# A change to a kernel

A Trainium2 kernel in raw Bass. Each change is traced through the code before it is run; then its result is given, and at the end why.

## The inputs

The reference program's inputs, by name, type and shape:

~~~text
x: float32 [4, 512, 1024]
ctx_4096: float32 [4, 64, 1024]
mask_BxS2_ik0: int32 [4, 64]
L0_xattn_lora_B: float32 [8, 1024, 64]
L0_xattn_router_W: float32 [8, 1024]
L0_xattn_router_b: float32 [8]
L1_xattn_Wq: float32 [1024, 1024]
L1_xattn_bq: float32 [1024]
L1_xattn_Wk: float32 [1024, 1024]
L1_xattn_bk: float32 [1024]
L1_xattn_Wv: float32 [1024, 1024]
L1_xattn_bv: float32 [1024]
L1_xattn_Wo: float32 [1024, 1024]
L1_xattn_bo: float32 [1024]
L1_xattn_ln_g: float32 [1024]
L1_xattn_ln_b: float32 [1024]
~~~

## The kernel

This version passes the check below. Parts that the changes do not touch are left out, as marked.

~~~python
from contextlib import ExitStack
import concourse.bass as bass
from concourse import mybir
F32 = mybir.dt.float32
F32R = mybir.dt.float32r
I32 = mybir.dt.int32
U8 = mybir.dt.uint8
ALU = mybir.AluOpType
ACT = mybir.ActivationFunctionType
AX_X = mybir.AxisListType.X
P = 128
NB = 4
TOK = 512
# ... lines 14 to 16 left out
KC = H // P
# ... lines 18 to 50 left out
AT_X = AT_B + 32768
AT_U = AT_X + 16384
# ... lines 53 to 87 left out
    out += [("route", 0), ("keys", 5)] + split("K", 7) + split("B", 0) + [("weigh", 0)] + split("B", 1) + [("keys", 6)] + split("B", 2, 3)
    out += [("keys", 7), ("keys_out",), ("expand", 0)] + split("V", 0, 1) + [("values", 0)] + split("V", 2)
    for c in range(KC - 1):
        out += up(0, c, split("V", c + 3) if c + 3 < KC else split("Q", c + 3 - KC)) + [("values", c + 1)]
    out += [("values_out",)] + up(0, 7, split("Q", 5, 4))
    beside = {0: {0: [("mask_in",)],
                  1: [("last_low", 0)] + split("Q", 6, 7) + [("flush", 0, 6), ("key_parts", 0)], 2: [("flush", 0, 7), ("key_parts", 1)],
                  3: split("Q", 2) + [("mask",), ("key_parts", 2)], 4: split("Q", 3) + tokens(1, 0, 1, 2),
                  5: [("key_parts", 3)] + tokens(1, 3, 4, 5), 6: tokens(1, 6, 7) + [("route", 1), ("weigh", 1)]}}
    for i in range(1, NB):
        beside[i] = {n: [("last_low", i)] * (n == 1) + [("flush", i, 5 + n)] * (n in (1, 2)) for n in range(KC)}
        if i < NB - 1:
            beside[i][1] += tokens(i + 1, 0, 1, 2)
            beside[i][2] += tokens(i + 1, 3, 4, 5)
            beside[i][3] += tokens(i + 1, 6, 7) + [("route", i + 1), ("weigh", i + 1)]
            beside[i][5] += [("expand", i + 1)]
            for n in range(KC - 1):
                beside[i][n] += [("output_weight", KC * (i - 1) + n)]
    for i in range(NB):
        for n, k in enumerate(Q_FIRST if i == 0 else range(KC)):
            out += [("query", i, 0, k)] + beside[i].get(n, [])
            if i == NB - 1 and n == 1:
                return out
        out += leave(i, 0, 0) + leave(i, 0, 1)
        if 0 < i < NB - 1:
            out += [("output_weight", KC * i - 1)]
        late = 1 if i == 0 else 0
        for k in range(KC - 1):
            out += [("query", i, 1, k)]
            if k == 0 and i == 0:
                out += [("expand", 1), ("output_weight_in",)]
            if k >= late:
                out += up(i + 1, k - late)
        held = out.pop()
        out += [("query", i, 1, KC - 1)] + leave(i, 1, 0) + [held]
        if late:
            out += up(i + 1, KC - 2, leave(i, 1, 1))
        else:
            out += leave(i, 1, 1)
        out += up(i + 1, KC - 1)
def second_phase():
    last = NB - 1
    left = {s: [("query", last, 0, s + 2)] for s in range(6)}
    left[0] += [("flush", last, KC - 1)]
    left[4] += [("exit_high", last, 0, 0)]
    left[5] += [("exit_low", last, 0, 0)] + leave(last, 0, 1)
    for n in range(8):
        pair, k = n // 4, n % 4
        left[6 + n] = [("pair", pair, 2 * k), ("pair", pair, 2 * k + 1)] + ([("pair_out", pair)] if k == 3 else [])
    out = []
    for s in range(STEPS):
        out += left.get(s, []) + [("step", s)]
    return out
def run(stages):
    for what, *index in first_phase() + [("zero",)] + second_phase():
        if what in stages:
            stages[what](*index)
def exits(i, g, part):
    order = (2, 3, 0, 1) if (i, g) == (NB - 1, 0) else (0, 1, 2, 3)
# ... lines 147 to 152 stand in the diff
def output_group(s):
    p, c = s // KC, s % KC
    return (4 * (p - 1), c % 2) if c >= 6 else (4 * (p - 2) + 1 + c // 2, c % 2)
def xattn_kernel(nc, xT, ctxT, mask, BT, rW, rb, WqT, WkT, WvT, biases, WoT, ln_g, ln_b, out):
    x_v = xT.rearrange("b (k p) t -> b k p t", p=P)
    w_v = {n: w.rearrange("(k p) n -> k p n", p=P) for n, w in
           (("Q", WqT), ("K", WkT), ("V", WvT), ("O", WoT), ("B", BT))}
    ctx_v = ctxT.rearrange("(k p) v -> p k v", p=P)
    h_d = nc.dram_tensor("h_rows", (NB, TOK, H), F32, kind="Internal").ap()
    q_d = nc.dram_tensor("q_cols", (NB, KC, P, 2, TOK), F32, kind="Internal").ap()
    k_d = nc.dram_tensor("keys", (2, NB, P, KC, V), F32, kind="Internal").ap()
    v_d = nc.dram_tensor("values", (2, NB * V, H), F32, kind="Internal").ap()
    o_d = nc.dram_tensor("output_weights", (2, KC, P, H), F32, kind="Internal").ap()
    h_blocks = h_d.rearrange("b (t p) (a j n) -> b a j p t n", p=B, a=P // B, n=2 * B)
    h_tiles = h_d.rearrange("b (t p) n -> (b t) p n", p=P)
    v_heads = v_d.rearrange("l (b v) (c g s d) -> l b g s v c d", v=V, g=2, s=2, d=HD)
    out_v = out.rearrange("b (t p) n -> (b t) p n", p=P)
    with ExitStack() as ctx:
        def sb(name, shape, dt=F32):
            return ctx.enter_context(nc.sbuf_tensor(name, shape, dt))
        def at(name, shape, offset, dt=F32):
            return nc.alloc_sbuf_tensor_at(name, shape, dt, offset=offset)
        def sem(name):
            return ctx.enter_context(nc.semaphore(name))
        ident = sb("ident", [P, P])
        bias_c = sb("bias_c", [P, 4, KC])
        bq_c, bk_c, bv_c, bo_c = (bias_c[:, k, :] for k in range(4))
        rw_c = sb("rw_c", [P, KC, NR])
        eps_c = sb("eps_c", [P, 1])
        mask_f = sb("mask_f", [P, NB, V])
        n_set = sb("n_set", [P, NB])
        n_inv = sb("n_inv", [P, NB])
        rb_b = sb("rb_b", [P, NR])
        lg_max = sb("lg_max", [P, BLOCKS])
        lg_sum = sb("lg_sum", [P, BLOCKS])
        lg_inv = sb("lg_inv", [P, BLOCKS])
        choose = sb("choose", [P, P], F32R)
        s_min = [sb(f"s_min{k}", [P, TU * HPC]) for k in range(2)]
        s_sum = [sb(f"s_sum{k}", [P, TU * HPC]) for k in range(2)]
        s_inv = [sb(f"s_inv{k}", [P, TU * HPC]) for k in range(2)]
        stats = sb("stats", [P, 2, 6])
        last_stats = sb("last_stats", [P, 4, 6])
        mv = sb("mv", [P, 2])
        log_var = sb("log_var", [P, 1])
        guess = sb("guess", [P, 1])
        nudge = sb("nudge", [P, 1])
        rstd = sb("rstd", [P, 1])
        offset = sb("offset", [P, 1])
        assert nc.sbuf_base <= BASE
        w_hi = at("w_hi", [P, KC, H], AT_W_HI, F32R)
        w_lo = at("w_lo", [P, KC, H], AT_W_LO, F32R)
        act_hi = at("act_hi", [P, KC, TOK], AT_ACT, F32R)
        act_lo = at("act_lo", [P, KC, TOK], AT_ACT + 16384, F32R)
        b_hi = at("b_hi", [P, RC, H], AT_B, F32R)
        b_lo = at("b_lo", [P, RC, H], AT_B + 16384, F32R)
        x_sb = at("x_sb", [P, KC, TOK], AT_X)
        u_hi = at("u_hi", [P, RC, TOK], AT_U, F32R)
        u_lo = at("u_lo", [P, RC, TOK], AT_U + 8192, F32R)
        u_f = [at(f"u_f{k}", [P, TOK], AT_U_SB + 2048 * k) for k in range(2)]
        x_hi = [at(f"x_hi{k}", [P, TOK], AT_U + 4096 * k, F32R) for k in range(3)]
        x_lo = [at(f"x_lo{k}", [P, TOK], AT_U + 4096 * k + 2048, F32R) for k in range(3)]
# ... lines 214 to 219 left out
        w_turned = at("w_turned", [P, TOK], AT_U_SB)
        bound = [at(f"bound{k}", [P, TOK], AT_SIGN + 2048 * k) for k in range(2)]
        finite = [at(f"finite{k}", [P, TOK], AT_FINITE + 512 * k, U8) for k in range(2)]
        h_t = [at(f"h_t{k}", [P, TOK], AT_H_T + 2048 * k) for k in range(3)]
        hn_sb = [at(f"hn_sb{k}", [P, BLOCKS, 2, B], AT_HN + 4096 * k) for k in range(2)]
        q_sb = [at(f"q_sb{k}", [P, 2, TOK], AT_QS + 4096 * k if k < 2 else AT_STAGE + 4096 * k, F32R) for k in range(4)]
        stage = [at(f"stage{k}", [P, H], AT_STAGE + 4096 * k if k < 4 else AT_QS + 4096 * (k - 4)) for k in range(6)]
        a_w = [at("a_w0", [P, KC, P], AT_A_RHS, F32R), at("a_w1", [P, KC, P], AT_SIGN + 4096, F32R)]
        a_sum = at("a_sum", [P, KC, R], AT_U_SB)
        ctx_t = at("ctx_t", [P, KC, NB * V], AT_U)
        ctx_hi = at("ctx_hi", [P, KC, NB * V], AT_W_HI + 3 * 4096, F32R)
        ctx_lo = at("ctx_lo", [P, KC, NB * V], AT_W_LO + 3 * 4096, F32R)
        kv_sb = [at(f"kv_sb{k}", [P, 2, HALF], (AT_W_HI, AT_W_LO)[k % 2] + (2 + k // 2) * 4096, F32R) for k in range(4)]
        k_full = at("k_full", [P, NB, KC, V], AT_QS)
        k_lo = at("k_lo", [P, NB, KC, V], AT_QS, F32R)
        k_hi = [at(f"k_hi{k}", [P, KC, V], AT_WO_SB + 2048 * (k % 2), F32R) for k in range(NB)]
        mask_i = at("mask_i", [P, NB * V], AT_U_SB, I32)
        wo_raw = [at(f"wo_raw{k}", [P, HALF], AT_STAGE + 2048 * k) for k in range(2)]
        wo_sb = [at(f"wo_sb{k}", [P, 2, HALF], (AT_STAGE + 4096, AT_WO_SB)[k], F32R) for k in range(2)]
        kbd = [at(f"kbd{n}", [P, HPC, KC, V], AT_B + 8192 * k, F32R) for k, n in enumerate(("_hi", "_lo"))]
        vbd = at("vbd", [P, KC, 2, P], AT_B + 16384, F32R)
        cx_raw = [at(f"cx_raw{k}", [P, 2, U], AT_B + 24576 + 2048 * k) for k in range(2)]
        cx_sum = [at(f"cx_sum{k}", [P, U], AT_B + 28672 + 1024 * k) for k in range(2)]
        ctx_at = (AT_X, AT_ACT)
        cx_hi = [at(f"cx_hi{u}", [P, KC, U], ctx_at[u], F32R) for u in range(2)]
        cx_lo = [at(f"cx_lo{u}", [P, KC, U], ctx_at[u] + 8192, F32R) for u in range(2)]
        s_sb = [at(f"s_sb{k}", [P, TU * HPC, V], AT_U + 2048 * k) for k in range(4)]
        p_hi = [at(f"p_hi{k}", [P, 2, U], AT_U + 8192 + 2048 * k, F32R) for k in range(2)]
        p_lo = [at(f"p_lo{k}", [P, 2, U], AT_U + 12288 + 2048 * k, F32R) for k in range(2)]
        qb = [at(f"qb{k}", [P, 2, U], AT_U_SB + 2048 * k, F32R) for k in range(4)]
        wo_at = [(AT_STAGE, AT_STAGE + 4096), (AT_SIGN + 4096, AT_FINITE)] + [
            (AT_W_HI + 4096 * k, AT_W_LO + 4096 * k) for k in range(6)]
        wo_hi = [at(f"wo_hi{k}", [P, H], wo_at[k][0], F32R) for k in range(KC)]
        wo_lo = [at(f"wo_lo{k}", [P, H], wo_at[k][1], F32R) for k in range(KC)]
        z_sb = [at(f"z_sb{k}", [P, H], (AT_W_HI, AT_W_LO)[k // 2] + 4096 * (6 + k % 2)) for k in range(4)]
        g_b = at("g_b", [P, H], AT_QS)
        lb_b = at("lb_b", [P, H], AT_QS + 4096)
        ps = ctx.enter_context(nc.psum_tensor("ps", [P, 8, 512], F32))
        ps_q = [ps[:, k, :] for k in range(4)]
        ps_k = [ps[:, c // 2, c % 2 * U:(c % 2 + 1) * U] for c in range(KC)]
        ps_up = [ps[:, 4, :], ps[:, 5, :]]
        ps_u = [ps[:, k, :] for k in (4, 6, 7, 5)]
        ps_a = ps[:, 7, :]
        ps_v = [ps[:, k, :].rearrange("p (g n) -> p g n", g=2) for k in range(2)]
        ps_o = [ps[:, 2, :], ps[:, 3, :]]
        ps_s = [ps[:, 4, :], ps[:, 5, :]]
        ps_t = [ps[:, 6, :].rearrange("p (g n) -> p g n", g=2), ps[:, 7, :].rearrange("p (g n) -> p g n", g=2)]
        ident_set, ident_ready, warm_set = sem("ident_set"), sem("ident_ready"), sem("warm_set")
        small_in, mask_in = sem("small_in"), sem("mask_in")
        x_in = [sem(f"x_in{c}") for c in range(KC)]
        rw_in, rb_in = sem("rw_in"), sem("rb_in")
        ctx_in = [sem(f"ctx_in{k}") for k in range(len(CTX_PARTS))]
        stage_in = [sem(f"stage_in{k}") for k in range(6)]
        half_in = [[sem(f"half_in{n}{half}") for half in range(2)] for n in range(HALVED)]
        half_hi, half_lo = sem("half_hi"), sem("half_lo")
        stage_hi, stage_lo = sem("stage_hi"), sem("stage_lo")
        ctxhi_done, ctxlo_done, a_step, mask_step = sem("ctxhi_done"), sem("ctxlo_done"), sem("a_step"), sem("mask_step")
        k_mm, k_bank, k_copied, v_mm = sem("k_mm"), sem("k_bank"), sem("k_copied"), sem("v_mm")
        khi_done, klo_done, k_stored = sem("khi_done"), sem("klo_done"), sem("k_stored")
# ... lines 279 to 285 stand in the diff
        bound_ready, edge_ready, h_ready = sem("bound_ready"), sem("edge_ready"), sem("h_ready")
        hhi_done, hlo_done = sem("hhi_done"), sem("hlo_done")
        h_shifted, hn_copied = sem("h_shifted"), sem("hn_copied")
        hn_stored = [sem(f"hn_stored{k}") for k in range(2)]
        block_mm, q_mm, qhi_done, q_copied = sem("block_mm"), sem("q_mm"), sem("qhi_done"), sem("q_copied")
        q_stored = [sem(f"q_stored{k}") for k in range(4)]
        wo_raw_in = [sem(f"wo_raw_in{k}") for k in range(2)]
        wohi_done, wolo_done = sem("wohi_done"), sem("wolo_done")
        wo_stored = [sem(f"wo_stored{k}") for k in range(2)]
        slot_free = sem("slot_free")
        zeroed, gain_in = sem("zeroed"), sem("gain_in")
        k_in = [sem(f"k_in{k}") for k in range(2)]
        v_in = [sem(f"v_in{k}") for k in range(2)]
        q_in = [sem(f"q_in{k}") for k in range(4)]
        wo_in = [sem(f"wo_in{k}") for k in range(KC)]
        s_mm, s_scaled, min_done = sem("s_mm"), sem("s_scaled"), sem("min_done")
        exp_done, inv_done, p_ready = sem("exp_done"), sem("inv_done"), sem("p_ready")
        sub_done, sum_done = sem("sub_done"), sem("sum_done")
        pt_mm, phi_done, plo_done = sem("pt_mm"), sem("phi_done"), sem("plo_done")
        pv_mm, cx_copied, cx_summed = sem("pv_mm"), sem("cx_copied"), sem("cx_summed")
        chi_done, clo_done = sem("chi_done"), sem("clo_done")
        o_mm, z_ready, bn_done, ag_done = sem("o_mm"), sem("z_ready"), sem("bn_done"), sem("ag_done")
        log_done, guess_done, nudge_done = sem("log_done"), sem("guess_done"), sem("nudge_done")
        rstd_done, offset_done, norm_done = sem("rstd_done"), sem("offset_done"), sem("norm_done")
        gain_done, out_ready = sem("gain_done"), sem("out_ready")
        last_gain, last_out = sem("last_gain"), sem("last_out")
        res_in = [sem(f"res_in{k}") for k in range(4)]
        out_stored = [sem(f"out_stored{k}") for k in range(4)]
        ALL = NB * KC
        ROUTE = 16
        def split_part(both, n):
            what, k = SEQ[n]
            return both["B"][:, k, :] if what == "B" else both["W"][:, slot_of(what, k), :]
        def tile_at(s, c_tile, shift):
            return 2 * (s // KC - shift) + c_tile
        block = ctx.enter_context(nc.Block())
        @block.sync
        def _(sp):
            def load_weight(n):
                what, k = SEQ[n]
                if n >= 6:
                    sp.wait_ge(stage_lo, BEHIND.index(n) + 1)
                sp.dma_start(stage[LANDS[n]][:], w_v[what][k]).then_inc(stage_in[LANDS[n]], 16)
            def load_behind(n):
                if BEHIND[n] is not None:
                    load_weight(BEHIND[n])
            def load_half(n, half):
                cols = slice(half * HALF, (half + 1) * HALF)
                sp.dma_start(stage[n][:, cols], w_v["K"][n][:, cols]).then_inc(half_in[n][half], 16)
            def load_x(i, c):
                sp.dma_start(x_sb[:, c, :], x_v[i, c]).then_inc(x_in[c], 16)
            def load_context(part):
                sp.dma_start(ctx_t[:, CTX_PARTS[part], :], ctx_v[:, CTX_PARTS[part], :]).then_inc(ctx_in[part], 16)
            load_half(0, 0)
            load_context(0)
            load_half(0, 1)
            for n in range(1, HALVED):
                if n < HALVED - 1:
                    load_context(n)
# ... lines 345 to 502 left out
                 "flush": flush, "exit_low": exit_low, "pair_out": pair_out, "output_weight_in": output_weight_in,
                 "output_weight": output_weight, "zero": zero, "step": step})
            for k in range(4):
                sp.wait_ge(out_stored[k], 16 * TILES // 4 + (16 if k == 3 else 0))
        @block.tensor
        def _(pe):
            def three(dst, pairs, first=True, last=True):
                n = len(pairs)
                for j, (lh, ll, rh, rl) in enumerate(pairs):
                    pe.matmul(dst, lh, rh, start=(first and j == 0), stop=False)
                    pe.matmul(dst, lh, rl, start=False, stop=False)
                    mm = pe.matmul(dst, ll, rh, start=False, stop=(last and j == n - 1))
                return mm
            pe.wait_ge(warm_set, 1)
            for n in range(WARM):
                pe.matmul(ps_up[0], act_hi[:, 0, 0:P], act_hi[:, 0, :], start=True, stop=True)
            def keys(k):
                slot = slot_of("K", k)
                def weight(w, c):
                    return w[:, slot, c * P:(c + 1) * P]
                if k == 0:
                    pe.wait_ge(ctxhi_done, 1)
                if k in (1, 2, 4):
                    pe.wait_ge(ctxlo_done, {1: 2, 2: 3, 4: 4}[k])
                for side in range(2):
                    chunks = range(4 * side, 4 * side + 4)
                    if k == 0:
                        pe.wait_ge((half_hi, stage_hi)[side], 1)
                        for c in chunks:
                            pe.matmul(ps_k[c], weight(w_hi, c), ctx_hi[:, 0, :], start=(c % 2 == 0), stop=False)
                        pe.wait_ge(ctxlo_done, 1)
                    if k < HALVED:
                        pe.wait_ge((half_lo, stage_lo)[side], k + 1)
                    elif side == 0:
                        pe.wait_ge(stage_lo, PLACE["K", k] + 1)
                    for c in chunks:
                        if k:
                            pe.matmul(ps_k[c], weight(w_hi, c), ctx_hi[:, k, :], start=False, stop=False)
                        pe.matmul(ps_k[c], weight(w_hi, c), ctx_lo[:, k, :], start=False, stop=False)
                        closes = k == KC - 1 and c % 2 == 1
                        mm = pe.matmul(ps_k[c], weight(w_lo, c), ctx_hi[:, k, :], start=False, stop=closes)
                        if closes:
                            mm.then_inc(k_bank, 1)
                if k < KC - 1:
                    mm.then_inc(k_mm, 1)
            def values(k):
                slot = slot_of("V", k)
                pe.wait_ge(stage_lo, PLACE["V", k] + 1)
                for g in range(4):
                    t, cols = g // 2, slice(g % 2 * HALF, (g % 2 + 1) * HALF)
                    if k == 0:
                        pe.wait_ge(k_copied, 2 * g + 2)
                    rows = slice(t * P, (t + 1) * P)
                    mm = three(ps_q[g], [(ctx_hi[:, k, rows], ctx_lo[:, k, rows], w_hi[:, slot, cols], w_lo[:, slot, cols])],
                               first=(k == 0), last=(k == KC - 1))
                mm.then_inc(v_mm, 1)
            def tokens(i, k):
                x_h, x_l = x_hi[k % 3][:], x_lo[k % 3][:]
                if k == 0:
# ... lines 562 to 568 stand in the diff
            def expand(i):
                if i == 0:
                    pe.wait_ge(choose_ready, 2 * RC)
                pe.wait_ge(w_ready, i + 1)
                wait(pe, t_ready, KC * i)
                for j in range(RC):
                    rows = slice(B * j, B * j + 4)
                    pe.matmul(ps_u[j], choose[rows, :], w_rows[rows, :], start=True, stop=True).then_inc(w_mm, 1)
            def update(i, c):
                m = KC * i + c
                if m == 0:
                    pe.wait_ge(stage_lo, PLACE["B", RC - 1] + 1)
                wait(pe, t_ready, m - 1)
                cols = slice(c * P, (c + 1) * P)
                for j in range(RC):
                    if c == 0:
                        pe.wait_ge(ulo_done, RC * i + j + 1)
                    mm = three(ps_up[c % 2], [(b_hi[:, j, cols], b_lo[:, j, cols], u_hi[:, j, :], u_lo[:, j, :])],
                               first=(j == 0), last=(j == RC - 1))
                mm.then_inc(up_mm, 1)
            def query(i, g, k):
                if i == 0 and g == 0:
                    pe.wait_ge(stage_lo, PLACE["Q", k] + 1)
                    first, last = k == Q_FIRST[0], k == Q_FIRST[-1]
                else:
                    first, last = k == 0, k == KC - 1
                if g == 0:
                    pe.wait_ge(hlo_done, KC * i + k + 1)
                for _, j in exits(i, g, 0) + exits(i, g, 1) if last else enumerate(range(4)):
                    if first:
                        if i == 0 and g == 0:
                            pe.wait_ge(vlo_done, j + 1)
                        else:
                            pe.wait_ge(q_copied, KC * i + 4 * g + j - 3)
                    cols = slice((4 * g + j) * P, (4 * g + j + 1) * P)
                    mm = three(ps_q[j], [(w_hi[:, k, cols], w_lo[:, k, cols], act_hi[:, k, :], act_lo[:, k, :])],
                               first=first, last=last)
                    if last:
                        mm.then_inc(q_mm, 1)
                if not last:
                    mm.then_inc(block_mm, 1)
            def pair(n, k):
                for j in range(2):
                    c = 4 + 2 * n + j
                    if k == 0:
                        pe.wait_ge(q_copied, ALL - (8 if n == 0 else 4) + j + 1)
                    cols = slice(c * P, (c + 1) * P)
                    mm = three(ps_q[2 + j], [(w_hi[:, k, cols], w_lo[:, k, cols], act_hi[:, k, :], act_lo[:, k, :])],
                               first=(k == 0), last=(k == KC - 1))
                    if k == KC - 1:
                        mm.then_inc(q_mm, 1)
                if n == 1 and k < KC - 1:
                    mm.then_inc(slot_free, 1)
            def scores(n):
                b, c = n // 16, n % KC
                pe.wait_ge(q_in[n % 4], 16 * (n // 4 + 1))
                if b == 0 or c < 4:
                    pe.wait_ge(k_in[0], 128 * (b + 1))
                else:
# ... lines 628 to 685 left out
                    p_transposed(s - 5)
                o, part = output_group(s)
                if o == GROUPS - 1:
                    last_projection(part)
                elif live(o, GROUPS):
                    projection(o, part)
                if live(s - 6, CHUNKS):
                    context(s - 6)
            run({"keys": keys, "values": values, "tokens": tokens, "expand": expand, "update": update,
                 "query": query, "pair": pair, "step": step})
        @block.vector
        def _(dve):
            dve.memset(act_hi[:, 0, :].bitcast(F32), 0.0).then_inc(warm_set, 1)
            def context_in(part):
                ks = CTX_PARTS[part]
                dve.wait_ge(ctxhi_done, part + 1)
                dve.tensor_tensor(ctx_lo[:, ks, :], ctx_t[:, ks, :], ctx_hi[:, ks, :], ALU.subtract).then_inc(ctxlo_done, 1)
            def adapter():
                for n in range(3):
                    if n >= 1:
                        dve.wait_ge(a_step, n)
                    dve.tensor_tensor(a_sum[:], ctx_t[:, :, 0:R] if n == 0 else a_sum[:],
                                      ctx_t[:, :, (n + 1) * R:(n + 2) * R], ALU.add).then_inc(a_step, 1)
                dve.wait_ge(a_step, 3)
                dve.tensor_copy(a_w[0][:, :, 0:R], a_sum[:]).then_inc(a_step, 1)
                dve.wait_ge(rw_in, 16)
                dve.tensor_copy(a_w[0][:, :, R + LOW:P], rw_c[:]).then_inc(a_step, 1)
                dve.wait_ge(a_step, 5)
                dve.wait_ge(a_clear, 1)
                dve.tensor_tensor(a_w[0][:, :, R:R + LOW], a_sum[:, :, 0:LOW], a_w[0][:, :, 0:LOW], ALU.subtract).then_inc(a_step, 1)
                dve.tensor_tensor(a_w[1][:, :, LOW:R], a_sum[:, :, LOW:R], a_w[0][:, :, LOW:R], ALU.subtract).then_inc(a_step, 1)
                dve.tensor_tensor(a_w[1][:, :, R + LOW:P], rw_c[:], a_w[0][:, :, R + LOW:P], ALU.subtract).then_inc(a_step, 1)
            def half(n, side):
                cols = slice(side * HALF, (side + 1) * HALF)
                s = slot_of("K", n)
                dve.wait_ge((half_hi, stage_hi)[side], n + 1)
                dve.tensor_tensor(w_lo[:, s, cols], stage[n][:, cols], w_hi[:, s, cols], ALU.subtract).then_inc((half_lo, stage_lo)[side], 1)
            def split(n):
                dve.wait_ge(stage_hi, n + 1)
                dve.tensor_tensor(split_part({"B": b_lo, "W": w_lo}, n), stage[LANDS[n]][:],
                                  split_part({"B": b_hi, "W": w_hi}, n), ALU.subtract).then_inc(stage_lo, 1)
            def key_parts(b):
                dve.wait_ge(khi_done, b + 1)
                dve.tensor_tensor(k_lo[:, b, :, :], k_full[:, b, :, :], k_hi[b][:], ALU.subtract).then_inc(klo_done, 1)
            def values_out():
                for g in range(4):
                    dve.wait_ge(vhi_done, g + 1)
                    dve.tensor_tensor(kv_sb[g][:, 1, :], ps_q[g], kv_sb[g][:, 0, :], ALU.subtract).then_inc(vlo_done, 1)
            def mask_addend():
                flat = mask_f[:].rearrange("p b v -> p (b v)")
                dve.wait_ge(mask_in, 16)
                dve.tensor_scalar(flat, mask_i[:], 0.0, None, ALU.not_equal).then_inc(mask_step, 1)
                dve.wait_ge(mask_step, 1)
                dve.tensor_reduce(n_set[:], mask_f[:], AX_X, ALU.add).then_inc(mask_step, 1)
                dve.wait_ge(mask_step, 2)
                dve.reciprocal(n_inv[:], n_set[:]).then_inc(mask_step, 1)
                dve.tensor_scalar(flat, mask_i[:], 0.0, FAR, ALU.is_equal, ALU.mult).then_inc(mask_step, 1)
                dve.wait_ge(mask_step, 4)
                dve.tensor_scalar(n_set[:], n_inv[:], 0.0, None, ALU.mult).then_inc(mask_step, 1)
# ... lines 745 to 753 stand in the diff
                if i == 0:
                    dve.wait_ge(rb_in, 16)
                dve.wait_ge(a_clear, i + 2)
                dve.wait_ge(a_copied, i + 1)
                dve.transpose(lg_blocks[QUAD], a_t[QUAD].rearrange("p (t n) -> p t n", n=B)).then_inc(route, 1)
                dve.tensor_tensor(a_t[0:LOW, :], a_t[0:LOW, :], a_t[R:R + LOW, :], ALU.add).then_inc(route, 1)
                dve.wait_ge(route, done + 1)
                dve.tensor_tensor(lg[QUAD], lg_blocks[QUAD, :, ROUTER:ROUTER + NR], rb_b[QUAD].unsqueeze(1).to_broadcast(bc),
                                  ALU.add).then_inc(route, 1)
                dve.wait_ge(route, done + 3)
                dve.tensor_reduce(lg_max[QUAD], lg[QUAD], AX_X, ALU.max).then_inc(route, 1)
                dve.wait_ge(route, done + 4)
                dve.tensor_tensor(lg[QUAD], lg[QUAD], lg_max[QUAD].unsqueeze(2).to_broadcast(bc), ALU.subtract).then_inc(route, 1)
                dve.tensor_copy(a_t[R:P, :], a_t[0:R, :]).then_inc(route, 1)
                dve.wait_ge(route_exp, i + 1)
                dve.tensor_reduce(lg_sum[QUAD], lg[QUAD], AX_X, ALU.add).then_inc(route, 1)
                dve.wait_ge(route, done + 7)
                dve.reciprocal(lg_inv[QUAD], lg_sum[QUAD]).then_inc(route, 1)
                dve.wait_ge(route, done + 8)
                dve.tensor_tensor(lg[QUAD], lg[QUAD], lg_inv[QUAD].unsqueeze(2).to_broadcast(bc), ALU.mult).then_inc(route, 1)
                dve.wait_ge(route, done + 9)
                weights = lg[QUAD].rearrange("p t (j s) -> p t j s", s=2)
                dve.tensor_copy(w_split[QUAD, :, :, 0:2], weights).then_inc(route, 1)
                dve.wait_ge(route, done + 10)
                dve.tensor_tensor(w_split[QUAD, :, :, 2:4], weights, w_split[QUAD, :, :, 0:2], ALU.subtract).then_inc(route, 1)
                dve.wait_ge(route, done + 11)
                for j in range(RC):
                    dve.tensor_copy(w_blocks[B * j:B * j + B, :, 0:4], w_split[QUAD, :, j, :]).then_inc(route, 1)
                dve.wait_ge(route, done + 15)
                dve.transpose(w_turned[:].rearrange("p (t n) -> p t n", n=B), w_blocks[:]).then_inc(route, 1)
            def expand(i):
                def low(j):
                    dve.wait_ge(uhi_done, RC * i + j + 1)
                    dve.tensor_tensor(u_lo[:, j, :], u_f[j % 2][:], u_hi[:, j, :], ALU.subtract).then_inc(ulo_done, 1)
                for j in range(RC):
                    if j >= 2:
                        low(j - 2)
                        dve.wait_ge(ulo_done, RC * i + j - 1)
                    dve.wait_ge(w_mm, RC * i + (j + 1 if j < 2 else RC))
                    dve.tensor_tensor(u_f[j % 2][:], ps_u[j], a_t[:], ALU.mult).then_inc(u_made, 1)
                low(2)
                low(3)
            def h_low(m):
                dve.wait_ge(hhi_done, m + 1)
                dve.tensor_tensor(act_lo[:, m % KC, :], h_t[m % 3][:], act_hi[:, m % KC, :], ALU.subtract).then_inc(hlo_done, 1)
            def rows(i, c):
                m = KC * i + c
                j = m // 2
                dve.wait_ge(h_shifted, m + 1)
                wait(dve, hn_stored[j % 2], 16 * P // B * (j // 2))
                dve.transpose(hn_sb[j % 2][:, :, m % 2, :], h_t[m % 3][:].rearrange("p (t n) -> p t n", n=B)).then_inc(hn_copied, 1)
            def update(i, c):
                m = KC * i + c
                t_c = x_sb[:, c, :]
                if c:
                    h_low(m - 1)
                dve.wait_ge(up_mm, m + 1)
                dve.scalar_tensor_tensor(t_c, ps_up[c % 2], LORA_SCALE, t_c, ALU.mult, ALU.add).then_inc(t_ready, 1)
                wait(dve, edge_ready, m - 1)
# ... lines 813 to 816 left out
            def select(i, c):
# ... lines 818 to 821 left out
                dve.scalar_tensor_tensor(h_t[m % 3][:], x_sb[:, c, :], 0.0, bound[m % 2][:], ALU.max, ALU.min).then_inc(edge_ready, 1)
                dve.wait_ge(f_ready, m + 1)
                dve.wait_ge(edge_ready, m + 1)
                dve.copy_predicated(h_t[m % 3][:], finite[m % 2][:], x_sb[:, c, :]).then_inc(h_ready, 1)
# ... lines 826 to 829 left out
            def q_low(n, bank, place):
                c = n % KC
                dve.wait_ge(qhi_done, place + 1)
                dve.scalar_tensor_tensor(q_sb[n % 4][:, 1, :], ps_q[bank], bq_c[:, c:c + 1], q_sb[n % 4][:, 0, :],
                                         ALU.add, ALU.subtract).then_inc(q_copied, 1)
# ... lines 835 to 840 left out
            def output_weight(n):
                dve.wait_ge(wohi_done, n + 1)
                dve.tensor_tensor(wo_sb[n % 2][:, 1, :], wo_raw[n % 2][:], wo_sb[n % 2][:, 0, :], ALU.subtract).then_inc(wolo_done, 1)
# ... lines 844 to 862 left out
            def p_low(n):
                dve.wait_ge(phi_done, n + 1)
                dve.tensor_tensor(p_lo[n % 2][:], ps_t[n % 2], p_hi[n % 2][:], ALU.subtract).then_inc(plo_done, 1)
# ... lines 866 to 929 left out
            for cols in halves:
                dve.scalar_tensor_tensor(z_sb[3][:, cols], z_sb[3][:, cols], mv[:, 0:1], g_b[:, cols],
                                         ALU.subtract, ALU.mult).then_inc(last_gain, 1)
# ... lines 933 to 938 left out
        def _(act):
# ... lines 940 to 985 left out
            def tokens(i, k):
# ... lines 987 to 990 left out
                if k >= 3:
                    act.wait_ge(a_mm, KC * i + k - 2)
                act.activation(x_hi[k % 3][:], x_sb[:, k, :], ACT.Copy).then_inc(xhi_done, 1)
            def router_exp(i):
                act.wait_ge(a_mm, KC * (i + 1))
                act.activation(a_t[:], ps_a, ACT.Copy).then_inc(a_copied, 1)
# ... lines 997 to 1055 left out
                act.activation(rest, rest, ACT.Exp, scale=-1.0).then_inc(exp_done, 1)
            def p_high(n):
                act.wait_ge(pt_mm, n + 1)
                wait(act, pv_mm, n - 1)
                act.activation(p_hi[n % 2][:], ps_t[n % 2], ACT.Copy).then_inc(phi_done, 1)
            def ctx_copy(n):
                act.wait_ge(pv_mm, n + 1)
                wait(act, cx_summed, 2 * (n - 1))
                act.activation(cx_raw[n % 2][:], ps_v[n % 2], ACT.Copy).then_inc(cx_copied, 1)
            def ctx_high(n):
                c, u = n % KC, n // KC
                act.wait_ge(cx_summed, 2 * n + 2)
                if c == 0:
                    wait(act, o_mm, 4 * (u - 1))
                if n == KC:
                    act.wait_ge(q_mm, ALL)
                act.activation(cx_hi[u % 2][:, c, :], cx_sum[n % 2][:], ACT.Copy).then_inc(chi_done, 1)
            def inverse_deviation(n):
                act.wait_ge(ag_done, n + 1)
                act.activation(log_var[:], mv[:, 1:2], ACT.Ln, bias=eps_c[:, 0:1]).then_inc(log_done, 1)
                act.wait_ge(log_done, n + 1)
                wait(act, rstd_done, n)
                act.activation(guess[:], log_var[:], ACT.Exp, scale=-0.5).then_inc(guess_done, 1)
            def normalise(n):
                z = z_sb[n % 4]
                if n == TILES - 1:
                    return
                act.wait_ge(offset_done, n + 1)
                act.activation(z[:], z[:], ACT.Identity, bias=offset[:, 0:1], scale=rstd[:, 0:1]).then_inc(norm_done, 1)
            def step(s):
                c = s % KC
                if live(s - 7, CHUNKS):
                    ctx_copy(s - 7)
                if live(s - 5, CHUNKS):
                    p_high(s - 5)
                if live(s - 2, CHUNKS):
                    exponential(s - 2)
                if live(s - 7, CHUNKS):
                    ctx_high(s - 7)
                for at_c, stage_, n in ((2, inverse_deviation, tile_at(s, 0, 2)), (4, normalise, tile_at(s, 0, 2)),
                                        (6, inverse_deviation, tile_at(s, 1, 2)), (0, normalise, tile_at(s, 1, 3))):
                    if c == at_c and live(n, TILES):
                        stage_(n)
            run({"context_in": context_in, "half": half, "split": split, "keys_out": keys_out, "key_parts": key_parts,
                 "tokens": tokens, "route": router_exp, "weigh": weigh,
                 "expand": expand, "select": select, "flush": flush, "exit_high": exit_high, "pair_out": pair_out,
                 "output_weight": output_weight, "zero": zero, "step": step})
        @block.gpsimd
        def _(pool):
            pool.memset(ident[:], 0.0).then_inc(ident_set, 1)
            pool.memset(eps_c[:], EPS).then_inc(ident_set, 1)
            pool.memset(a_w[1][:].bitcast(F32), 0.0).then_inc(a_clear, 1)
            pool.memset(w_blocks[:], 0.0).then_inc(a_clear, 1)
            pool.wait_ge(ident_set, 2)
            pool.affine_select(out=ident[:], in_=ident[:], compare_op=ALU.not_equal, fill=1.0, base=0,
                               pattern=[[-1, P]], channel_multiplier=1).then_inc(ident_ready, 1)
            pool.wait_ge(ident_ready, 1)
            for j in range(RC):
                for s in range(2):
# ... lines 1115 to 1125 stand in the diff
                pool.wait_ge(bound_ready, ALL)
                for z in (kbd[0], kbd[1], vbd):
                    pool.memset(z[:].bitcast(F32), 0.0).then_inc(zeroed, 1)
            def normalise_p(n):
                c = n % KC
                pool.wait_ge(inv_done, n + 1)
                pool.tensor_tensor(s_sb[c % 4][:], s_sb[c % 4][:],
                                   s_inv[c % 2][:].unsqueeze(2).to_broadcast([P, TU * HPC, V]), ALU.mult).then_inc(p_ready, 1)
            def subtract_min(n):
                c = n % KC
                rest = s_sb[c % 4][:, ACT_HEADS:, :]
                pool.wait_ge(min_done, n + 1)
                pool.tensor_tensor(rest, rest, s_min[c % 2][:, ACT_HEADS:].unsqueeze(2).to_broadcast(
                    [P, TU * HPC - ACT_HEADS, V]), ALU.subtract).then_inc(sub_done, 1)
            def newton(n):
                pool.wait_ge(guess_done, n + 1)
                pool.tensor_scalar(nudge[:], mv[:, 1:2], EPS, guess[:, 0:1], ALU.add, ALU.mult).then_inc(nudge_done, 1)
                pool.wait_ge(nudge_done, 3 * n + 1)
                pool.tensor_scalar(nudge[:], nudge[:], guess[:, 0:1], -0.5, ALU.mult, ALU.mult).then_inc(nudge_done, 1)
                pool.wait_ge(nudge_done, 3 * n + 2)
                pool.tensor_scalar(nudge[:], nudge[:], 1.5, None, ALU.add).then_inc(nudge_done, 1)
                pool.wait_ge(nudge_done, 3 * n + 3)
                wait(pool, norm_done, n)
                pool.tensor_tensor(rstd[:], nudge[:], guess[:], ALU.mult).then_inc(rstd_done, 1)
                if n == TILES - 1:
                    return
                pool.wait_ge(rstd_done, n + 1)
                pool.tensor_scalar(offset[:], mv[:, 0:1], rstd[:, 0:1], -1.0, ALU.mult, ALU.mult).then_inc(offset_done, 1)
            def ctx_low(n):
                c, u = n % KC, n // KC % 2
                pool.wait_ge(chi_done, n + 1)
                pool.tensor_tensor(cx_lo[u][:, c, :], cx_sum[n % 2][:], cx_hi[u][:, c, :], ALU.subtract).then_inc(clo_done, 1)
            def gain(n, half):
                cols = slice(half * HALF, (half + 1) * HALF)
                if n == 0 and half == 0:
                    pool.wait_ge(gain_in, 32)
                pool.wait_ge(norm_done, n + 1)
                pool.tensor_tensor(z_sb[n % 4][:, cols], z_sb[n % 4][:, cols], g_b[:, cols], ALU.mult).then_inc(gain_done, 1)
            def shift(n, half):
                cols = slice(half * HALF, (half + 1) * HALF)
                pool.wait_ge(gain_done, 2 * n + half + 1)
                pool.tensor_tensor(z_sb[n % 4][:, cols], z_sb[n % 4][:, cols], lb_b[:, cols], ALU.add).then_inc(out_ready, 1)
            def step(s):
                c = s % KC
                if live(s - 2, CHUNKS):
                    subtract_min(s - 2)
                if live(s - 3, CHUNKS):
                    normalise_p(s - 3)
                for at_c, n in ((3, tile_at(s, 0, 2)), (7, tile_at(s, 1, 2))):
                    if c == at_c and live(n, TILES):
                        newton(n)
                if c == 6 and live(s - 7, CHUNKS):
                    ctx_low(s - 7)
                for at_c, stage_, n, half in (
                        (5, gain, tile_at(s, 0, 2), 0), (6, gain, tile_at(s, 0, 2), 1),
                        (7, shift, tile_at(s, 0, 2), 0), (0, shift, tile_at(s, 0, 3), 1),
                        (1, gain, tile_at(s, 1, 3), 0), (2, gain, tile_at(s, 1, 3), 1),
                        (3, shift, tile_at(s, 1, 3), 0), (4, shift, tile_at(s, 1, 3), 1)):
                    if c == at_c and live(n, TILES - 1):
# ... lines 1185 to 1219 left out
~~~

## The check

Each version is built for the chip and then run in the instruction-level simulator with its race detector on. The run must end, and the outputs must be finite and agree with the reference within bounds. A version can fail by a data race, a semaphore race, a deadlock, NaN or inf, wrong values, a read of memory that it has not written, or a refusal by the build. The simulator fills memory that was never written with NaN and refuses most reads of bytes that still belong to an earlier tile.

## Change 1, to the kernel above

~~~diff
--- before.py
+++ after.py
@@ -147,6 +147,8 @@
     return [(place, order[place]) for place in (2 * part, 2 * part + 1)]
 def live(n, total):
     return 0 <= n < total
+def low_on_pool(i, k):
+    return i > 0 or k % 2 == 0
 def wait(eng, sem, value):
     if value > 0:
         eng.wait_ge(sem, value)
@@ -279,7 +281,8 @@
         vhi_done, vlo_done = sem("vhi_done"), sem("vlo_done")
         v_stored = [sem(f"v_stored{k}") for k in range(4)]
         a_clear, choose_ready = sem("a_clear"), sem("choose_ready")
-        xhi_done, xlo_done, a_mm, a_copied = sem("xhi_done"), sem("xlo_done"), sem("a_mm"), sem("a_copied")
+        xhi_done, xlo_done, xlo_odd = sem("xhi_done"), sem("xlo_done"), sem("xlo_odd")
+        a_mm, a_copied = sem("a_mm"), sem("a_copied")
         route, route_exp, w_ready, w_mm = sem("route"), sem("route_exp"), sem("w_ready"), sem("w_mm")
         u_made, uhi_done, ulo_done = sem("u_made"), sem("uhi_done"), sem("ulo_done")
         up_mm, t_ready, f_ready = sem("up_mm"), sem("t_ready"), sem("f_ready")
@@ -562,7 +565,10 @@
                     if i == 0:
                         pe.wait_ge(a_step, 8)
                     wait(pe, u_made, RC * i)
-                pe.wait_ge(xlo_done, KC * i + k + 1)
+                if low_on_pool(i, k):
+                    pe.wait_ge(xlo_done, KC * i + k + 1 - KC // 2 if i else k // 2 + 1)
+                else:
+                    pe.wait_ge(xlo_odd, k // 2 + 1)
                 pe.matmul(ps_a, a_w[0][:, k, :], x_h, start=(k == 0), stop=False)
                 pe.matmul(ps_a, a_w[0][:, k, :], x_l, start=False, stop=False)
                 pe.matmul(ps_a, a_w[1][:, k, :], x_h, start=False, stop=(k == KC - 1)).then_inc(a_mm, 1)
@@ -745,9 +751,9 @@
                 dve.wait_ge(mask_step, 5)
                 dve.tensor_tensor(mask_f[:], mask_f[:], n_set[:].unsqueeze(2).to_broadcast([P, NB, V]), ALU.add).then_inc(mask_step, 1)
             def tokens(i, k):
-                if i == 0:
+                if not low_on_pool(i, k):
                     dve.wait_ge(xhi_done, k + 1)
-                    dve.tensor_tensor(x_lo[k % 3][:], x_sb[:, k, :], x_hi[k % 3][:], ALU.subtract).then_inc(xlo_done, 1)
+                    dve.tensor_tensor(x_lo[k % 3][:], x_sb[:, k, :], x_hi[k % 3][:], ALU.subtract).then_inc(xlo_odd, 1)
             def router(i):
                 done = ROUTE * i
                 bc = [QUAD.stop - QUAD.start, BLOCKS, NR]
@@ -1115,11 +1121,12 @@
                     rows, high, low = slice(B * j, B * j + B), B * j + s, B * j + 2 + s
                     pool.tensor_tensor(choose[rows, R * s:R * s + R], ident[rows, high:high + 1].to_broadcast([B, R]),
                                        ident[rows, low:low + 1].to_broadcast([B, R]), ALU.add).then_inc(choose_ready, 1)
+                    pool.wait_ge(choose_ready, 2 * j + s + 1)
             def tokens(i, k):
                 if i and k == 0:
                     pool.wait_ge(ulo_done, RC * i)
                     pool.memset(w_blocks[:], 0.0).then_inc(a_clear, 1)
-                if i:
+                if low_on_pool(i, k):
                     pool.wait_ge(xhi_done, KC * i + k + 1)
                     pool.tensor_tensor(x_lo[k % 3][:], x_sb[:, k, :], x_hi[k % 3][:], ALU.subtract).then_inc(xlo_done, 1)
             def zero():
~~~

### Trace

1. The diff, in order.
 - `low_on_pool(i, k)` is new: true for every k when i > 0, and for even k when i = 0.
 - Semaphores: `xlo_odd` is added, and `a_mm, a_copied` are declared on their own line.
 - PE `tokens`: the single wait on `xlo_done` becomes a choice between `xlo_done` and `xlo_odd`.
 - DVE `tokens`: runs only for block 0, odd k, writes `x_lo[k % 3]` and increments `xlo_odd`.
 - Pool preamble: a wait on `choose_ready` after each of the eight `choose` writes.
 - Pool `tokens`: also runs for block 0, even k. It reads `x_sb[:, k, :]` and `x_hi[k % 3]`, writes `x_lo[k % 3]` and increments `xlo_done`.

2. Are all tiles written exactly once? Block 0: Pool takes k = 0, 2, 4, 6 and DVE takes 1, 3, 5, 7. Blocks 1 to 3: Pool takes all eight. The DVE condition `not low_on_pool(i, k)` is the complement of Pool's, so no tile is missed or written twice.

3. Counts on `xlo_done`, now incremented by Pool only. Block 0 leaves 1, 2, 3, 4 for k = 0, 2, 4, 6, and PE waits `k // 2 + 1` = 1, 2, 3, 4. Python parses the argument as `(KC * i + k + 1 - KC // 2) if i else (k // 2 + 1)`. For i = 1, k = 0 it gives 8 + 0 + 1 - 4 = 5, and Pool's fifth increment is that tile. For i = 2, k = 3 it gives 16 + 4 - 4 = 16, and Pool has made 4 + 8 + 4 = 16. For i = 3, k = 7 it gives 24 + 8 - 4 = 28, against 4 + 24 = 28. Each wait needs exactly the increment of its own tile.

4. Counts on `xlo_odd`: DVE makes 1, 2, 3, 4 at k = 1, 3, 5, 7, and PE waits `k // 2 + 1` = 1, 2, 3, 4. One engine increments each semaphore, so two producers cannot meet a wait in different ways. The old code shared `xlo_done` between DVE and Pool; the new one does not. Keeping the old semaphore for both would have let a later even tile stand in for an odd one, and the split removes that.

5. Does Pool read finished inputs? `pool.wait_ge(xhi_done, KC * i + k + 1)` with i = 0, k = 6 gives 7, and ACT increments once per tile, so `x_hi[0]` for tile 6 is complete. ACT read `x_sb[:, 6, :]` to make it, so the load had to land before that. The ACT wait on `x_in` lies in the omitted lines 987 to 990, but Pool is ordered behind the same read of the same bytes.

6. Rotation of the three buffers: could Pool overwrite `x_lo[0]` for k = 6 while PE still reads tile 3? Tile 3 was written by DVE, so this is a write after another engine's write and PE's read. ACT at k = 6 waits `a_mm` >= 0 + 6 - 2 = 4, meaning the last matmul of tile 3 is complete. PE had waited `xlo_odd` >= 2 for tile 3, so DVE's write is behind it. Pool waits for ACT's `xhi_done` 7, which follows that. At k = 3 the owners reverse: ACT waits `a_mm` >= 1, PE had waited `xlo_done` >= 1, and DVE waits `xhi_done` >= 4. At k = 7, ACT waits `a_mm` >= 5, covering tile 4. Every reuse across engines is ordered through `a_mm`.

7. Overwriting of `x_hi` while Pool still reads it: ACT's next write of the slot waits `a_mm` of the earlier tile, and PE issued that tile only after Pool's or DVE's low part was signalled. This closes.

8. Does the region alias something that DVE read before? `values` covers two row tiles of P, so NB * V = 256 and `ctx_t` is 8 * 256 * 4 = 8192 bytes from `AT_U`. `x_lo[0]` lies at `AT_U` + 2048 to + 4096, which is `ctx_t` chunks 2 and 3. `x_hi[0]` lies over chunks 0 and 1, `x_lo[1]` over 6 and 7, and `x_lo[2]` at + 10240 is clear. DVE reads `ctx_t` in `context_in` and `adapter`. Formerly DVE's own write to `x_lo[0]` came after these reads, behind its wait on `xhi_done`; now Pool's write needs a path too.

9. That path: `adapter` reads `ctx_t[:, :, 0:R]` and three further column ranges over all chunks. ACT's `x_hi[0]` overwrites chunks 0 and 1, which those same adapter instructions read, so ACT must already be ordered behind all three reads. `adapter` has no context wait of its own before its first read, so it depends on `context_in` for every part coming before it on DVE. An ACT wait that covers the adapter also covers those earlier subtractions. The exact ACT lines 987 to 990 are left out; Pool inherits whatever they hold through `xhi_done` >= 1. ACT's own reads of `ctx_t` are waited for by DVE's `context_in` through `ctxhi_done`, so an ACT wait that covers the adapter covers them as well.

10. Later users of the bytes. DVE `update` writes `x_sb[:, c, :]` in block 0. Its `up_mm` follows PE work after `w_ready` and `ulo_done`, all downstream of `a_copied`, and `router_exp` waits `a_mm` >= 8. PE waited for all four Pool tiles and all four DVE tiles before that count. The `u_hi` and `u_lo` buffers over the same area depend on `u_made`, also behind `a_mm` 8. No Pool read stays open.

11. Can the new Pool work deadlock? Pool tile 0 waits ACT tile 0. ACT tile 3 waits `a_mm` 1, which needs Pool tile 0 and `a_step` 8. `a_step` 6 to 8 need `a_clear` >= 1, given by the first Pool memset of `a_w[1]`, long before Pool's `tokens`. DVE tile 1 needs only `xhi_done` 2. Each of these dependencies goes to a lower tile, to an earlier stage of the same tile (ACT, then Pool or DVE, then PE), to `adapter` or to the preamble, so no cycle forms among them. The block 0 placement in the stage list is left out, but all engines take it from one `first_phase()`.

12. The added `choose_ready` waits: values 2j + s + 1 run 1 to 8, each following the increment that supplies it. At j = 3, s = 1 the wait is 8, with eight increments made. PE still waits `2 * RC` = 8. `ident` was already waited for by `ident_ready`. These waits only serialise Pool. The Trainium skill's GPSIMD page warns that consecutive Pool instructions are no barrier between cores, and here the serialising is stronger, not weaker.

13. Legality: Pool's subtraction has SBUF operands only and an F32R output, the form it already ran for i > 0. No PSUM operand is involved. In `tokens`, `w_blocks` is still cleared only under `if i and k == 0`, so with the preamble's two memsets `a_clear` is 2 at block 0 and i + 2 later. One extra semaphore brings the printed list to about 150, against the 256 on the core, of which some are reserved.

14. Weighing: counts, rotation, aliasing and progress all close. The riskiest new access is Pool's write of `x_lo[0]` over `ctx_t`, closed by `pool.wait_ge(xhi_done, KC * i + k + 1)`, since ACT's own overlapping write must already follow the DVE readers. The remaining doubt is an omitted line that uses the old `xlo_done` count or a narrower ACT wait. The forecast is that the version passes.

Verdict before the run: it passes the check (chance of passing: 90 in 100).

### Result

The version passed the check. It also gave the right result on a Trainium2 chip.

## Why change 1 passed

A near version failed with a data race:

~~~text
RaceCondition: Serialization hazard (Pool instruction with Q7 core 0 reading SBUF partitions 32-47 then Pool instruction with Q7 core 2 reading SBUF partitions 32-47): the earlier instruction is Pool instruction #14 and engine Pool is only synchronized with Pool instructions through #10 when the current instruction issues; two Q7 cores both reading, or both writing, the same 16 SBUF partitions at the same time can corrupt data and hang the Pool engine (seen on trn2 hardware). Make the Pool engine wait for the earlier instruction's completion before it issues the current one.
Earlier instruction:
[cut]
~~~

From that version to this one:

~~~diff
--- before.py
+++ after.py
@@ -1122,4 +1122,5 @@
                     pool.tensor_tensor(choose[rows, R * s:R * s + R], ident[rows, high:high + 1].to_broadcast([B, R]),
                                        ident[rows, low:low + 1].to_broadcast([B, R]), ALU.add).then_inc(choose_ready, 1)
+                    pool.wait_ge(choose_ready, 2 * j + s + 1)
             def tokens(i, k):
                 if i and k == 0:
~~~

The new risk is Pool's own queue. Each `choose` write takes `ident[rows, ...]` and `choose[rows, ...]`, with `rows` starting at `B * j`. Q7 cores are counted from that start, so for the slice starting at partition 32, core 0 handles 32-47. The change also gives Pool `x_lo[k % 3]` in block 0, a full-height `tensor_tensor` in which core 2 handles 32-47. For the first block-0 subtraction, nothing in `pool.wait_ge(xhi_done, KC * i + k + 1)` waits for the `choose` writes.

`pool.wait_ge(choose_ready, 2 * j + s + 1)` does. Its last value is 8, so all eight writes are complete before any `tokens` work.

The near version differs by that line alone. Its message reports core 0 then core 2 reading partitions 32-47, with instruction #14 not waited for. The likely pair is a `choose` write of j = 1 and the first block-0 subtraction.

Before the change, the next full-height Pool work in the printed code was in block 1, after `pool.wait_ge(ulo_done, RC * i)`; Pool's stage table is left out. That wait came behind PE's `choose_ready` wait of `2 * RC`, through `w_mm`, `u_made` and `uhi_done`. The same-partition rule comes from the message. The GPSIMD page of the Trainium skill supports only the broader point that consecutive Pool instructions are not a barrier between cores.

The trace in hindsight. The forecast was right, but the trace missed the real risk. Step 12 is false in "These waits only serialise Pool": the line also keeps the j = 1 to 3 reads apart from the full-height subtraction, where cores are numbered differently, and without it the near version failed. It cited the right warning but did not compare the start partitions. Step 14 named the `ctx_t` overlap as riskiest, though the near failure was elsewhere. Steps 3, 4 and 6 recount correctly: 5, 16 and 28 on `xlo_done`, 1 to 4 on `xlo_odd`, and `a_mm` 1, 4 and 5. Step 9 rested on ACT lines left out and an inference from the kernel before the change having passed, and step 11 on the stage list left out. The pass settles those doubts for the checker.

To carry over. When work moves onto Pool, compare its start partition with those of the Pool instructions still unwaited before it; if different Q7 cores would touch the same 16 partitions, look for a completion wait between them.
